# A change to a kernel

A Trainium2 kernel in raw Bass. Each change is traced through the code before it is run; then its result is given, and at the end why.

## The inputs

From the reference program:

~~~python
kernel_name = 'mk_vit_tower_postln_d1_tok_img768_r4_d5e3ba'
~~~

The reference program's inputs, by name, type and shape:

~~~text
x: float32 [64, 3, 96, 96]
L0_tok_W: float32 [192, 768]
L0_tok_b: float32 [192]
L0_attn_w_qkv: float32 [192, 576]
L0_attn_w_proj: float32 [192, 192]
L0_attn_b_proj: float32 [192]
L0_attn_temperature: float32 [12, 1, 1]
L0_ffn_input_ids: int32 [1, 512]
L0_ffn_gate_w: float32 [192, 8]
L0_ffn_gate_bias: float32 [8]
L0_ffn_w1: float32 [8, 192, 768]
L0_ffn_w2: float32 [8, 768, 192]
L0_ffn_w3: float32 [8, 192, 768]
L0_ffn_w1s: float32 [192, 768]
L0_ffn_w2s: float32 [768, 192]
L0_ffn_w3s: float32 [192, 768]
~~~

## The kernel

This version passes the check below. Parts that the changes do not touch are left out, as marked.

~~~python
from contextlib import ExitStack
import numpy as np
import concourse.bass as bass
from concourse import mybir
ALU = mybir.AluOpType
ACT = mybir.ActivationFunctionType
AX = mybir.AxisListType
F32 = mybir.dt.float32
F16 = mybir.dt.float16
I32 = mybir.dt.int32
IMAGES, CHAN, SIDE, PATCH = 64, 3, 96, 16
GRID = SIDE // PATCH
# ... lines 13 to 15 left out
C = 192
# ... lines 17 to 23 left out
G = 8
GT = G * N
GROUPS = IMAGES // G
TM = 96
GTILES = GT // TM
E, I = 8, 768
IC = I // 128
XT = 128
SHT = TOKENS // XT
# ... lines 33 to 41 left out
C2 = C - C1
UPW = 2 * I
DNW = IC * C
STW = 2 * UPW + DNW
TAIL, MAIN, DOWN = 0, UPW, 2 * UPW
MAIN_LO, DOWN_LO = STW, STW + UPW
WF = STW + UPW + DNW
# ... lines 49 to 52 left out
NSC = 5
# ... lines 54 to 62 left out
    return out, at
PAR, PAR_W = _columns([
    ("wtok", KI * C), ("wq", 2 * 2 * RT), ("wk", 2 * 2 * RT), ("wv", 2 * C), ("wproj", 2 * C),
    ("btok", 2), ("bproj", 2), ("wgate", 2 * E), ("temp", TRIPLES), ("gbias", E)])
CON, CON_W = _columns([
    ("ident", 128), ("before", XT), ("eye", N), ("qmask", HH), ("omask", HH), ("rank8", E),
    ("rowid", SHT), ("padid", 1), ("steps", SHT), ("tileno", RTILES), ("upto", E * E), ("below", E * E)])
def build_program(nc, xT, params, consts, w_all, out, xbuf, dbuf, ybuf, rbuf):
    ctx = ExitStack()
    def sb(name, shape, dt=F32):
        return ctx.enter_context(nc.sbuf_tensor(name, shape, dt))
    def sem(name):
        return ctx.enter_context(nc.semaphore(name))
# ... lines 76 to 81 stand in the diff
        wstat = sb("wstat", [128, 4])
        wscale = sb("wscale", [128, 1])
        rscale = sb("rscale", [128, E + 1])
        shc = sb("shc", [128, NSC])
        tile_w = sb("tile_w", [1, RTILES], I32)
        sct = sb("sct", [128, NSC, RTILES])
        ones = sb("ones", [128, 128])
        mhalf = sb("mhalf", [128, 3 * E])
        phalf = sb("phalf", [TM, GTILES * E])
        rl = sb("rl", [TM, 12, GTILES * E])
        rtop = sb("rtop", [TM, 2, GTILES])
        rout = sb("rout", [TM, GTILES, 3, E])
        ones16 = sb("ones16", [128, XT], F16)
# ... lines 95 to 143 left out
        h1 = over("vv", 0, (SHT, HW))
        h1_id = over("vv", 0, (SHT * HW,)).bitcast(I32).rearrange("p (k n) -> p k n", n=HW)[:, :, ROW_ID]
        acc = over("vv", SHT * HW, (SHT, C))
        assert a_at["vv"] == B_FROM and 2 * C + IC * XT <= a_at["vv"] - a_at["kT"]
        assert 2 * WF == SHT * 2 * C * 2
        fin = view(W16[:, WF:3 * WF].bitcast(F32), (SHT, 2, C))
        SE = SHT * E
        def routing(at, *shape):
            return view(par[:, at:at + int(np.prod(shape))], shape)
        R3 = routing(0, SHT, 3, E)
        own_at = 3 * SE
        small_at = 9 * SE
# ... lines 156 to 162 stand in the diff
        def K(name):
            a, b = CON[name]
            return con[:, a:b]
        wtok = P("wtok").rearrange("p (c n) -> p c n", c=KI)
        wq = P("wq").rearrange("p (c t n) -> p c t n", c=2, t=2)
        wk = P("wk").rearrange("p (c t n) -> p c t n", c=2, t=2)
        wv = P("wv").rearrange("p (c n) -> p c n", c=2)
        wproj = P("wproj").rearrange("p (t n) -> p t n", t=2)
        wgate = P("wgate").rearrange("p (c n) -> p c n", c=2)
        ident = K("ident")
        s_par = sem("params_in")
        s_xin = sem("group_in")
# ... lines 175 to 196 left out
        s_pj = sem("proj_done")
        s_var = sem("var_ready")
        s_rstd = sem("rstd_ready")
        s_h1 = sem("h1_ready")
        s_h1o = sem("h1_out")
        s_hTd = sem("h1T_done")
        s_h1T = sem("h1T_ready")
        s_lg = sem("logits_done")
        s_lgr = sem("logits_ready")
        s_ntemp = sem("temperature_mask")
        s_st = sem("stats_ready")
        s_ag = sem("mean_var_ready")
        s_su = sem("sums_ready")
        s_ext = sem("heads_partly_read")
        s_win = [sem(f"weights_in_{x}") for x in ("main", "tail")]
        s_wm = sem("weights_row_squares")
        s_wM = sem("weights_squares")
        s_wst = sem("weights_scale_steps")
        s_ws = sem("weights_scale")
        s_whi = sem("weights_hi")
        s_wlo = sem("weights_lo")
        s_ra = sem("softplus_act")
        s_rg = sem("choice_chain")
        s_rs = sem("sqrt_ready")
        s_rc = sem("choice_ready")
        s_rco = sem("choice_out")
        s_rlast = sem("last_choice_out")
        s_rin = sem("choices_in")
        s_route = sem("routing_chain")
        s_both = sem("both_choices")
# ... lines 227 to 244 left out
        s_yd = sem("y_done")
        s_y = sem("y_read")
        s_yo = [sem(f"y_out{i}") for i in range(2)]
        s_shc = sem("shared_scales")
# ... lines 249 to 262 left out
        def wait_apart(eng, signal, count):
            count = count if isinstance(count, int) else eng.compute_val(count)
            eng.wait_ge(s_par, 32)
            eng.wait_ge(signal, count)
# ... lines 267 to 281 left out
        ZPART = RTILES // (GROUPS - 2)
        BATCHES = [(0, 6), (6, 12), (12, 18)]
        LATE = SHT - 2
        NORMS = [(0, 6), (6, 12), (12, LATE), (LATE, SHT)]
        RUNS = [(0, 0, 9), (0, 9, SHT), (1, 0, 9), (1, 9, SHT)]
        FIN_AT = SH1 + RTILES + 5
        EMBED_AFTER = (2, 5, 8, 11, 13, 15)
        COUNT_AT = 3
        WEIGHTS_AT = COUNT_AT + 2
        STRAIGHT = SH1
        block = ctx.enter_context(nc.Block())
        @block.sync
# ... lines 294 to 304 stand in the diff
                             zero.rearrange("p (o n) -> p o n", o=1).to_broadcast([128, tiles, HW])
                             ).then_inc(s_zfill, 16)
            def store_group(g):
                sp.wait_ge(s_h1, g * GTILES + GTILES)
                sp.dma_start(xbuf[bass.ds(g * GT, GT), :].rearrange("(t p) n -> p t n", p=TM),
                             h1g).then_inc(s_h1o, 16)
            def store_choice(g):
                sp.wait_ge(s_rc, g + 1)
                sp.dma_start(rbuf[bass.ds(g * GT, GT), :].rearrange("(t p) n -> p t n", p=TM),
                             rout[:, :, :, :].rearrange("p t w e -> p t (w e)")).then_inc(s_rco, 16)
            sp.dma_start(par[:, :], params).then_inc(s_par, 16)
            load_group(0)
# ... lines 317 to 341 stand in the diff
            def load_x(row, b):
                for at, a, n in ((0, 0, C1), (C1, C1, C2), (C, C1, C2)):
                    sp.dma_start(xt[:, b, at:at + n], xbuf[bass.ds(row, XT), a:a + n]).then_inc(s_xl[b], 16)
            def load_slots(t, b):
                sp.dma_start(xt[:, b, 0:C], dbuf[bass.ds(t * XT, XT), 0:C]).then_inc(s_xl[b], 16)
                sp.dma_start(xt[:, b, C:2 * C1], dbuf[bass.ds(t * XT, XT), C1:C]).then_inc(s_xl[b], 16)
                sp.dma_start(slot[:, bass.ds(t, 1), :], dbuf[bass.ds(t * XT, XT), C:HW]
                             .rearrange("p (o n) -> p o n", o=1)).then_inc(s_xl[b], 16)
            sp.wait_ge(s_tok, 2 * GROUPS)
# ... lines 351 to 357 stand in the diff
                             ).then_inc(s_h1in[q], 16)
            sp.wait_ge(s_xd, 1)
            load_x(2 * XT, 0)
            store_group(GROUPS - 1)
# ... lines 362 to 369 stand in the diff
            load_h1(0)
            sp.wait_ge(s_xd, 3)
            load_x(4 * XT, 0)
            load_h1(1)
            sp.wait_ge(s_xd, 4)
            load_x(5 * XT, 1)
            load_h1(2)
            def next_x(skipped):
                def body(n, b):
                    sp.wait_ge(s_xd, n - 1)
                    load_x((n - skipped) * XT, b)
                return body
# ... lines 382 to 408 left out
        def _(pe):
            def embed(g, mt):
# ... lines 411 to 415 left out
                def chunk(c):
                    if c == 0:
                        wait()
                    m = pe.matmul(bank[mt][0:HC, 0:GT], wtok[:, c, mt * HC:(mt + 1) * HC], xin[:, c, :],
# ... lines 420 to 423 left out
            def project(g, x):
                if x == 0:
                    pe.wait_ge(s_hT, g * 2 + 2)
                elif not first(g):
                    pe.wait_ge(s_sm, g * 2)
                w, b0 = ((wq, 0), (wk, 6))[x]
                for tp in range(2):
                    for c in range(2):
                        m = pe.matmul(bank[b0 + tp][0:RT, 0:GT], w[0:HC, c, tp, :], hT[:, c, :, 0:N],
                                      start=(c == 0), stop=(c == 1))
                    m.then_inc(s_qk, 1)
            def values(g):
                pe.wait_ge(s_q, g * 2 + 2)
                for half in range(2):
                    for pair in range(2):
                        at = half * 4 + pair * 2
                        for c in range(2):
                            st = hT[:, c, at:at + 2, :].rearrange("p r m -> p (r m)")
                            m = pe.matmul(bank[half][:, pair * C:(pair + 1) * C], st, wv[0:HC, c, :],
                                          start=(c == 0), stop=(c == 1))
                    m.then_inc(s_vd, 1)
            def scores(g, h, between=None):
                if h == 0:
                    pe.wait_ge(s_q, g * 2 + 2)
                    pe.wait_ge(s_k, g * 2 + 2)
                n = 0
                for tp in range(2):
                    for b in range(4):
                        for j in range(2):
                            im, at = h * 4 + b, (tp * 4 + b) * N
                            m = pe.matmul(bank[4 + 2 * h + j][0:ROWS, at:at + N],
                                          qblk[64 * j:64 * j + 48, tp, im, :],
                                          kT[64 * j:64 * j + 48, tp, im * N:(im + 1) * N], start=True, stop=True)
                            n += 1
# ... lines 458 to 464 stand in the diff
                wait_apart(pe, s_pn, g * 2 + h + 1)
                for pair in range(2):
                    for j in range(2):
                        for tp in range(2):
                            at = ((j * 2 + tp) * 2 + pair) * 2
                            src = S[h][:, at:at + 2, :].rearrange("p r m -> p (r m)")
                            m = pe.transpose(bank[2 + pair][:, (tp * 2 + j) * ROWS:(tp * 2 + j + 1) * ROWS],
                                             src, ident[0:ROWS, 0:ROWS])
                    m.then_inc(s_T, 1)
            def heads(g, h):
                pe.wait_ge(s_v, g * 2 + 2)
                if h == 1:
# ... lines 477 to 480 left out
                for r in range(2):
                    for tp in range(2):
                        for pair in range(2):
                            for j in range(2):
# ... lines 485 to 487 left out
                                m = pe.matmul(bank[4 + r][64 * j:64 * j + wide, at:at + ROWS],
# ... lines 489 to 492 left out
            def proj(g):
                pe.wait_ge(s_oT, g * 4 + 4)
                pe.wait_ge(s_h0b, g + 1)
                for t in range(GTILES):
                    o = bank[6 + t // 2][0:TM, (t % 2) * C:(t % 2 + 1) * C]
# ... lines 498 to 504 left out
            def router_T(g, b0=2):
                pe.wait_ge(s_h1, g * GTILES + GTILES)
                for t in range(GTILES):
                    for c in range(2):
                        at = ((t % 2) * 2 + c) * TM
                        m = pe.transpose(bank[b0 + t // 2][0:HC, at:at + TM],
# ... lines 511 to 513 left out
            def router(g, b0=2):
                pe.wait_ge(s_h1T, g * 2 + 2)
                for t in range(GTILES):
                    for c in range(2):
                        m = pe.matmul(bank[b0 + 1][0:TM, 400 + t * E:400 + (t + 1) * E], h1T[:, t, c, :],
                                      wgate[0:HC, c, :], start=(c == 0), stop=(c == 1))
                m.then_inc(s_lg, 1)
            def weights_sum(e, o):
                pe.wait_ge(s_wm, e * 2 + 2)
                for part in range(2):
                    m = pe.matmul(o, ones[:, :], wsq[:, part:part + 1], start=(part == 0), stop=(part == 1),
                                  skip_group_check=True)
                m.then_inc(s_wM, 1)
            def counts(i):
                pe.wait_ge(s_both, 1)
                pe.wait_ge(s_xT, i + 2)
                o = bank[7][:, 2 * XT:2 * XT + SE + E]
# ... lines 531 to 539 left out
            def X(i, b):
# ... lines 541 to 543 left out
                if isinstance(i, int) and i == COUNT_AT + 2:
                    pe.wait_ge(s_cntr, 1)
                for c in range(2):
                    m = pe.transpose(bank[7][:, c * XT:(c + 1) * XT], xt[:, b, c * C1:(c + 1) * C1], ident)
                m.then_inc(s_xd, 1)
            def U(i, b, off):
                pe.wait_ge(s_xT, i + 1)
                for n in range(2):
                    for k in range(2):
                        if not first(i):
                            pe.wait_ge(s_sg if k == 0 else s_up, i * 2 + n - 1)
                        col = k * I + n * (I // 2)
                        parts = ((0, 0, MAIN), (0, 0, MAIN_LO), (1, 0, MAIN), (0, 1, TAIL), (1, 1, TAIL))
                        for z, (lo, tail, at) in enumerate(parts):
                            m = pe.matmul(bank[2 * k + n][:, 0:I // 2], xT16[:, b, lo, tail, :],
                                          W16[:, bass.ds(off + at + col, I // 2)],
                                          start=(z == 0), stop=(z == len(parts) - 1))
                        m.then_inc(s_ud, 1)
            def H(i):
                for q in range(2):
                    pe.wait_ge(s_h, i * 2 + q + 1)
                    for c in range(3):
# ... lines 566 to 577 stand in the diff
                                      start=(ic == 0 and z == 0), stop=(ic == IC - 1 and z == 2))
                m.then_inc(s_yd, 1)
            def shared(i):
# ... lines 581 to 587 stand in the diff
                    X(i + 1, 1 - b)
# ... lines 589 to 595 stand in the diff
                put = embed(0, mt)
                for c in range(KI):
# ... lines 598 to 603 stand in the diff
                if not start:
                    router_T(g - 1)
                scores(g, 1, None if last else embed(g + 1, 1))
                if not start:
                    router(g - 1)
                    pe.wait_ge(s_lgr, g)
                probsT(g, 0)
                if not last:
                    project(g + 1, 0)
                heads(g, 0)
                probsT(g, 1)
                if not last:
                    project(g + 1, 1)
                heads(g, 1)
                if not last:
                    values(g + 1)
                    pe.wait_ge(s_k, g * 2 + 4)
                else:
                    X(0, 0)
                    pe.wait_ge(s_xT, 1)
                proj(g)
            group(0, start=True)
            with pe.Fori(1, GROUPS - 1) as g:
                group(g)
            group(GROUPS - 1, last=True)
            U(0, 0, 0)
            router_T(GROUPS - 1, 4)
            X(1, 1)
# ... lines 632 to 638 stand in the diff
            step(SH1, 0, shared, expert_of)
            tiles_from(pe, SH1 + 1, SH2, lambda i, b: step(i, b, expert_of, expert_of))
            step(SH2, SH2 % 2, expert_of, shared)
            tiles_from(pe, SH2 + 1, ALLT - 1, lambda i, b: step(i, b, shared, shared))
            step(ALLT - 1, (ALLT - 1) % 2, shared, shared, more=False)
            H(ALLT - 1)
            D(ALLT - 1, 0)
        @block.scalar
        def _(act):
            AC = nc.scalar
            def hT_out(g):
                if not first(g):
                    act.wait_ge(s_h0b, g)
                for mt in range(2):
                    act.wait_ge(s_tok, g * 2 + mt + 1)
                    AC.activation(hT[:, mt, :, 0:N], bank[mt][0:HC, 0:GT].rearrange("p (b n) -> p b n", b=G),
                                  ACT.Identity, bias=P("btok")[0:HC, mt:mt + 1]).then_inc(s_hT, 1)
            def k_out(g):
                for tp in range(2):
                    act.wait_ge(s_qk, g * 4 + 3 + tp)
                    AC.copy(kT[:, tp, :], bank[6 + tp][0:RT, 0:GT]).then_inc(s_k, 1)
            def v_out(g):
                for half in range(2):
                    act.wait_ge(s_vd, g * 2 + half + 1)
                    AC.copy(vv[:, half * 2:half * 2 + 2, :],
                            bank[half][:, 0:2 * C].rearrange("p (a n) -> p a n", a=2)).then_inc(s_v, 1)
            def exps(g, h):
                act.wait_ge(s_sub, g * 2 + h + 1)
                AC.activation(S[h][:, :, 0:N], S[h][:, :, 0:N], ACT.Exp).then_inc(s_ex, 1)
            def probsT_out(g, h):
                for pair in range(2):
                    act.wait_ge(s_T, g * 4 + h * 2 + pair + 1)
                    AC.copy(PT[h][:, pair, :], bank[2 + pair][:, 0:TRIPLES * ROWS]).then_inc(s_PT, 1)
            def h1T_out(g, b0=2):
                act.wait_ge(s_hTd, g * 2 + 1)
                AC.copy(h1T[:, 0:2, :, :], bank[b0][0:HC, 0:4 * TM]
                        .rearrange("p (t c n) -> p t c n", t=2, c=2)).then_inc(s_h1T, 1)
                act.wait_ge(s_hTd, g * 2 + 2)
                AC.copy(h1T[:, 2, :, :], bank[b0 + 1][0:HC, 0:2 * TM]
                        .rearrange("p (c n) -> p c n", c=2)).then_inc(s_h1T, 1)
            def logits_out(g, b0=2):
                act.wait_ge(s_lg, g + 1)
                if not first(g):
                    act.wait_ge(s_rc, g)
                src = bank[b0 + 1][0:TM, 400:400 + GTILES * E]
                AC.activation(rl[:, 1, :], src, ACT.Abs).then_inc(s_ra, 1)
                AC.copy(rl[:, 0, :], src).then_inc(s_lgr, 1)
                act.wait_ge(s_ra, g * 3 + 1)
                AC.activation(rl[:, 2, :], rl[:, 1, :], ACT.Exp, scale=-1.0).then_inc(s_ra, 1)
# ... lines 688 to 709 stand in the diff
                    logits_out(g - 1)
                exps(g, 1)
# ... lines 712 to 723 stand in the diff
                return sct[:, c, bass.ds(i - SH1, 1)]
            def x_hi(i, b):
                act.wait_ge(s_xd, i + 1)
                AC.activation(xT16[:, b, 0, :, :], bank[7][:, 0:2 * XT].rearrange("p (c n) -> p c n", c=2),
                              ACT.Copy, scale=XS).then_inc(s_xh, 1)
            def silu(i, col):
                for n in range(2):
                    if not first(i):
                        act.wait_ge(s_h, i * 2 + n - 1)
                    wait_apart(act, s_ud, i * 4 + 2 * n + 1)
                    AC.activation(sg[:, n * (I // 2):(n + 1) * (I // 2)], bank[n][:, 0:I // 2], ACT.Silu,
                                  scale=col).then_inc(s_sg, 1)
            def h_hi(i, col):
                for q in range(2):
                    wait_apart(act, s_hd, i * 2 + q + 1)
                    AC.activation(hhT[:, 0, q * 3:q * 3 + 3, :], bank[4 + q][:, 0:3 * XT]
                                  .rearrange("p (c n) -> p c n", c=3), ACT.Copy, scale=col).then_inc(s_hhi, 1)
            def y_out(i, b, reused=True):
# ... lines 742 to 744 left out
                wait_apart(act, s_yd, i + 1)
                AC.activation(yy[:, b, :], bank[6][:, 0:C], ACT.Copy,
                              scale=slot_ys[:, bass.ds(i - SH1, 1)]).then_inc(s_y, 1)
            def final_norm(q):
                lo, hi = NORMS[q]
                act.wait_ge(s_fnm, q + 1)
                for k in range(lo, hi):
                    m = AC.activation(acc[:, k, :], acc[:, k, :], ACT.Identity, scale=frs[:, k:k + 1],
                                      bias=fnm[:, k:k + 1])
                m.then_inc(s_fn, 1)
            def step(i, b, prev, cur, more=True):
                h_hi(i - 1, scale(i - 1, H_S) if prev else shc[:, H_S:H_S + 1])
                if more:
                    x_hi(i + 1, 1 - b)
# ... lines 759 to 768 stand in the diff
                group(g)
            group(GROUPS - 1, last=True)
            x_hi(0, 0)
            act.wait_ge(s_shc, 1)
            silu(0, shc[:, SILU_S:SILU_S + 1])
            h1T_out(GROUPS - 1, 4)
            x_hi(1, 1)
            logits_out(GROUPS - 1, 4)
            h_hi(0, shc[:, H_S:H_S + 1])
            softplus_ln(GROUPS - 1)
# ... lines 779 to 788 stand in the diff
            for i in (SH1 + 1, SH1 + 2):
                step(i, i % 2, True, True)
                y_out(i - 1, (i - 1) % 2, reused=False)
            def routed(i, b):
                step(i, b, True, True)
                y_out(i - 1, 1 - b)
            tiles_from(act, SH1 + 3, SH2, routed)
            step(SH2, SH2 % 2, True, False)
            y_out(SH2 - 1, (SH2 - 1) % 2)
            tiles_from(act, SH2 + 1, ALLT - 1, lambda i, b: step(i, b, False, False))
            step(ALLT - 1, (ALLT - 1) % 2, False, False, more=False)
            h_hi(ALLT - 1, shc[:, H_S:H_S + 1])
# ... lines 801 to 803 left out
        def _(dve):
            V = nc.vector
            def q_out(g):
                for tp in range(2):
                    dve.wait_ge(s_qk, g * 4 + 1 + tp)
                    src = bank[tp][0:RT, 0:GT].rearrange("p (b o n) -> p b o n", b=G, o=1).to_broadcast([RT, G, HH, N])
# ... lines 810 to 812 left out
            def mask_max(g, h):
                dve.wait_ge(s_S, g * 2 + h + 1)
                s = S[h][:, :, 0:N]
                for j in range(2):
                    m = V.tensor_tensor(S[h][:, j * 8:j * 8 + 8, 0:N].rearrange("p (t b) m -> p t b m", t=2),
                                        bank[4 + 2 * h + j][0:ROWS, 0:8 * N].rearrange("p (t b m) -> p t b m", t=2, b=4),
# ... lines 819 to 831 left out
            def heads_out(g, h, between=lambda: None):
                for r in range(2):
                    dve.wait_ge(s_O, g * 4 + h * 2 + r + 1)
                for k in range(HH):
                    for r in range(2):
                        src = bank[4 + r][0:RT, 0:4 * ROWS].rearrange("p (t a x) -> p t a x", t=2, a=2)[:, :, :, k * N:(k + 1) * N]
# ... lines 838 to 847 left out
            def norm(g, between):
                for t in range(GTILES):
                    dve.wait_ge(s_pj, g * GTILES + min(2 * (t // 2) + 2, GTILES))
                    V.bn_stats(stats[:, t, :], bank[6 + t // 2][0:TM, (t % 2) * C:(t % 2 + 1) * C]).then_inc(s_st, 1)
# ... lines 852 to 863 left out
                for t in range(GTILES):
                    V.tensor_scalar(h1g[:, t, :], bank[6 + t // 2][0:TM, (t % 2) * C:(t % 2 + 1) * C],
                                    mv[:, t, 0:1], rstd[:, t:t + 1], ALU.subtract, ALU.mult).then_inc(s_h1, 1)
            def choice(g):
# ... lines 868 to 870 left out
                def step(ins):
                    n[0] += 1
                    ins.then_inc(s_rg, 1)
# ... lines 874 to 930 left out
                        m.then_inc(s_rc, 1)
                assert n[0] == ROUTE_G
            def weights_scale(e, total):
                dve.wait_ge(s_wM, e + 1)
                V.tensor_scalar(wstat[:, 0:1], total, 2.0 ** -120, None, ALU.max).then_inc(s_wst, 1)
                dve.wait_ge(s_wst, e * 4 + 1)
                V.tensor_scalar(wstat[:, 1:2].bitcast(I32), wstat[:, 0:1].bitcast(I32), 1, 0x3F800000,
                                ALU.logical_shift_right, ALU.bitwise_and).then_inc(s_wst, 1)
                dve.wait_ge(s_wst, e * 4 + 2)
                V.tensor_scalar(wstat[:, 2:3], wstat[:, 1:2], 2.0 ** 64, None, ALU.mult).then_inc(s_wst, 1)
                dve.wait_ge(s_wst, e * 4 + 3)
                V.tensor_copy(rscale[:, bass.ds(e, 1)], wstat[:, 2:3])
# ... lines 943 to 957 stand in the diff
                V.tensor_scalar(cols(CLIP_HI), q, LIMIT * XS * WS, None, ALU.mult)
                V.tensor_scalar(cols(CLIP_LO), q, -LIMIT * XS * WS, None, ALU.mult)
                V.tensor_scalar(cols(H_S), r, HS / (XS * WS), None, ALU.mult)
                V.tensor_scalar(cols(Y_S), r, 1.0 / (HS * WS), None, ALU.mult).then_inc(done, 1)
            def group(g, start=False, last=False):
                steps = iter(()) if start else choice(g - 1)
                def between(count=1):
# ... lines 965 to 982 stand in the diff
                    x_lo(0, 0)
                norm(g, between)
                between(ROUTE_G)
            def scale(i, c):
                return sct[:, c, bass.ds(i - SH1, 1)]
            def x_lo(i, b):
                dve.wait_ge(s_xh, i + 1)
                V.scalar_tensor_tensor(out=xT16[:, b, 1, :, :], in0=bank[7][:, 0:2 * XT].rearrange("p (c n) -> p c n", c=2),
                                       scalar=XS, in1=xT16[:, b, 0, :, :], op0=ALU.mult, op1=ALU.subtract).then_inc(s_xT, 1)
            def h_lo(i, col):
                for q in range(2):
                    dve.wait_ge(s_hhi, i * 2 + q + 1)
                    V.scalar_tensor_tensor(out=hhT[:, 1, q * 3:q * 3 + 3, :], in0=bank[4 + q][:, 0:3 * XT]
# ... lines 996 to 998 left out
            def up_h(i, hi, lo):
                for n in range(2):
                    part = slice(n * (I // 2), (n + 1) * (I // 2))
                    dve.wait_ge(s_ud, i * 4 + 2 * n + 2)
                    V.tensor_scalar(up[:, part], bank[2 + n][:, 0:I // 2], hi, lo, ALU.min, ALU.max).then_inc(s_up, 1)
# ... lines 1004 to 1009 left out
            def y_add(i, t):
                dve.wait_ge(s_yd, i + 1)
                V.scalar_tensor_tensor(out=acc[:, bass.ds(t, 1), :].rearrange("p o n -> p (o n)"), in0=bank[6][:, 0:C],
                                       scalar=shc[:, Y_S:Y_S + 1],
                                       in1=h1[:, bass.ds(t, 1), 0:C].rearrange("p o n -> p (o n)"),
                                       op0=ALU.mult, op1=ALU.add).then_inc(s_y, 1)
            def step(i, b, prev, cur, more=True, aside=None):
                h_lo(i - 1, scale(i - 1, H_S) if prev else shc[:, H_S:H_S + 1])
                if more:
                    x_lo(i + 1, 1 - b)
                if aside:
                    aside()
                if cur:
                    up_h(i, scale(i, CLIP_HI), scale(i, CLIP_LO))
                else:
                    up_h(i, shc[:, CLIP_HI:CLIP_HI + 1], shc[:, CLIP_LO:CLIP_LO + 1])
            dve.wait_ge(s_par, 32)
            V.tensor_copy(before16[:, :], K("before"))
            V.tensor_scalar(ntemp, P("temp")[0:ROWS], -1.0, None, ALU.mult).then_inc(s_ntemp, 1)
            dve.wait_ge(s_ntemp, 1)
            for tp in range(2):
                for j in range(2):
                    t = 2 * tp + j
                    V.tensor_scalar(tmask[:, j, tp, :], K("eye")[0:ROWS], ntemp[:, t:t + 1], 1.0,
                                    ALU.mult, ALU.add).then_inc(s_ntemp, 1)
# ... lines 1035 to 1042 stand in the diff
            n = [0]
            def link(ins, wait=True):
                n[0] += 1
                ins.then_inc(s_route, 1)
                if wait:
                    dve.wait_ge(s_route, n[0])
            flat = lambda i: routing(3 * SE + i * SE, SE)
            cube = lambda i: routing(3 * SE + i * SE, SHT, E)
            over_k = lambda v: v.rearrange("p (o e) -> p o e", o=1).to_broadcast([XT, SHT, E])
            chosen = [R3[:, :, c, :] for c in range(2)]
            score = R3[:, :, 2, :]
            ends, nt, base = (routing(small_at + i * E, E) for i in range(3))
            posf = [routing(small_at + 3 * E + i * SHT, SHT) for i in range(2)]
# ... lines 1056 to 1059 left out
            def positions():
                dve.wait_ge(s_cnt, 1)
                rows = routing(3 * SE, SHT + 1, E)
                V.tensor_copy(rows.rearrange("p k e -> p (k e)"), bank[7][:, 2 * XT:2 * XT + SE + E]).then_inc(s_cntr, 1)
                dve.wait_ge(s_cntr, 1)
                count = rows[:, SHT, :]
                ge, sq = cube(2).rearrange("p k e -> p (k e)").rearrange("p (e s) -> p e s", e=E), routing(3 * SE + 3 * SE, E, E)
                link(V.tensor_tensor(ge, count.rearrange("p (e o) -> p e o", o=1).to_broadcast([XT, E, SHT]),
# ... lines 1068 to 1080 left out
            def tile_tables():
# ... lines 1082 to 1092 left out
                link(V.tensor_scalar(r[0:1], idx[0:1], float(WF), float(WF), ALU.mult, ALU.add))
# ... lines 1094 to 1100 left out
                scale_columns(lambda c: sct[:, c, :], r, q, s_pos)
# ... lines 1102 to 1113 left out
            CLIPS = shc[:, CLIP_HI:CLIP_HI + 1], shc[:, CLIP_LO:CLIP_LO + 1]
            up_h(0, *CLIPS)
            x_lo(1, 1)
            steps = choice(GROUPS - 1)
            def choose(count):
                for _ in range(count):
                    next(steps, None)
            step(1, 1, False, False, aside=lambda: choose(ROUTE_GS))
            dve.wait_ge(s_h1in[0], 16)
            y_add(0, 0)
            step(2, 0, False, False, aside=lambda: choose(ROUTE_G))
            y_add(1, 1)
            for i in range(3, STRAIGHT):
                if i == 6:
                    for q in (1, 2):
                        dve.wait_ge(s_h1in[q], 16)
                step(i, i % 2, False, False)
                if i == COUNT_AT:
# ... lines 1132 to 1146 stand in the diff
                y_add(i - 1, i - 1)
            tiles_from(dve, STRAIGHT, SH1, shared)
            dve.wait_ge(s_pos, 2)
            step(SH1, 0, False, True)
            y_add(SH1 - 1, SH1 - 1)
            tiles_from(dve, SH1 + 1, SH2, lambda i, b: step(i, b, True, True))
            def finish(q):
                lo, hi = NORMS[q]
                rows = acc[:, lo:hi, :]
                if hi < SHT:
                    dve.wait_ge(s_y01, q + 1)
                    V.tensor_tensor(rows, rows, fin[:, lo:hi, 0, :], ALU.add).then_inc(s_fa, 1)
# ... lines 1159 to 1180 left out
            for i in range(SH2, ALLT):
                step(i, i % 2, i == SH2, False, more=(i < ALLT - 1))
                if i > SH2:
                    if i - 1 - RTILES == LATE:
                        dve.wait_ge(s_hy, 1)
                    y_add(i - 1, i - 1 - RTILES)
                if i == ALLT - 1:
                    finish(0)
            h_lo(ALLT - 1, shc[:, H_S:H_S + 1])
            finish(1)
            mean_rstd(0)
            y_add(ALLT - 1, SHT - 1)
# ... lines 1193 to 1198 left out
        def _(pool):
# ... lines 1200 to 1230 left out
            def group(g, start=False, last=False):
                normalise(g, 0)
                normalise(g, 1)
                if not start:
                    scores_sqrt(g - 1)
                pool.wait_ge(s_var, g + 1)
                PO.tensor_tensor(rstd, veps, mhalf[0:TM, 0:GTILES], ALU.pow).then_inc(s_rstd, 1)
                if not last:
                    h0b_out(g + 1)
            h0b_out(0)
            group(0, start=True)
            group(1)
            with pool.Fori(2, GROUPS - 1) as g:
                group(g)
            group(GROUPS - 1, last=True)
            scores_sqrt(GROUPS - 1)
            pool.wait_ge(s_rc, GROUPS)
            PO.dma_start(rbuf[(GROUPS - 1) * GT:TOKENS, :].rearrange("(t p) n -> p t n", p=TM),
                         rout[:, :, :, :].rearrange("p t w e -> p t (w e)")).then_inc(s_rlast, 16)
            pool.wait_ge(s_rlast, 16)
            pool.wait_ge(s_rco, 16 * (GROUPS - 1))
            pool.wait_ge(s_pj, GROUPS * GTILES)
# ... lines 1253 to 1256 left out
            pool.wait_ge(s_zfill, 16 * (GROUPS - 1))
            pool.wait_ge(s_wgt, 1)
            pool.wait_ge(s_pos, 1)
            def dispatch(r):
                c, lo, hi = RUNS[r]
                for k in range(lo, hi):
                    PO.indirect_dma_start(dbuf[:, :], bass.IndirectOffsetOnAxis(ap=pos[:, c, k:k + 1], axis=0),
# ... lines 1264 to 1276 left out
            def store_slots(t):
# ... lines 1278 to 1280 left out
                PO.indirect_dma_start(ybuf[:, :], bass.IndirectOffsetOnAxis(ap=slot[:, t, 0:1].bitcast(I32), axis=0),
# ... lines 1282 to 1322 left out
def kernel(x, L0_tok_W, L0_tok_b, L0_attn_w_qkv, L0_attn_w_proj, L0_attn_b_proj, L0_attn_temperature,
# ... lines 1324 to 1365 left out
    tail = np.concatenate([w_up[:, C1:], w_up[:, C1:]], 1)
    down = w2.reshape(E + 1, IC, 128, C).transpose(0, 2, 1, 3).reshape(E + 1, 128, DNW)
    arrays = {
        "xT": patches.reshape(KI, 128, TOKENS), "params": params, "consts": consts,
        "w_all": np.concatenate([tail, w_up[:, :C1], down], 2)}
# ... lines 1371 to 1382 left out
~~~

## The check

Each version is built for the chip and then run in the instruction-level simulator with its race detector on. The run must end, and the outputs must be finite and agree with the reference within bounds. A version can fail by a data race, a semaphore race, a deadlock, NaN or inf, wrong values, a read of memory that it has not written, or a refusal by the build. The simulator fills memory that was never written with NaN and refuses most reads of bytes that still belong to an earlier tile.

## Change 1, to the kernel above

~~~diff
--- before.py
+++ after.py
@@ -76,6 +76,7 @@
     with ctx:
         W16 = sb("W16", [128, (E + 1) * WF], F16)
         stage = sb("stage", [128, STW])
+        stage_1 = W16[:, (E - 1) * WF:(E + 1) * WF].bitcast(F32)[:, 0:STW]
         par = sb("par", [128, PAR_W])
         con = sb("con", [128, CON_W])
         wsq = sb("wsq", [128, 2])
@@ -156,7 +157,6 @@
         assert small_at + 3 * RTILES + 2 * SHT + 5 * E <= PAR["btok"][0] and RTILES * E <= 3 * SE
         bank = [ctx.enter_context(nc.psum_tensor(f"bank{i}", [128, 512], F32)) for i in range(8)]
         wtotal = bank[5][:, 500:501]
-        wtotal_last = bank[6][:, 256:257]
         def P(name):
             a, b = PAR[name]
             return par[:, a:b]
@@ -294,11 +294,11 @@
         def _(sp):
             def load_group(g):
                 sp.dma_start(xin, xT[:, :, bass.ds(g * GT, GT)].rearrange("c p n -> p c n")).then_inc(s_xin, 16)
-            def load_main(e):
-                sp.dma_start(stage[:, MAIN:STW], w_all[bass.ds(e, 1), :, MAIN:STW]
+            def load_main(e, staged=stage):
+                sp.dma_start(staged[:, MAIN:STW], w_all[bass.ds(e, 1), :, MAIN:STW]
                              .rearrange("o p n -> p (o n)")).then_inc(s_win[0], 16)
-            def load_tail(e):
-                sp.dma_start(stage[:, TAIL:MAIN], w_all[bass.ds(e, 1), :, TAIL:MAIN]
+            def load_tail(e, staged=stage):
+                sp.dma_start(staged[:, TAIL:MAIN], w_all[bass.ds(e, 1), :, TAIL:MAIN]
                              .rearrange("o p n -> p (o n)")).then_inc(s_win[1], 16)
             def zero_rows(tile, tiles):
                 sp.dma_start(dbuf[bass.ds(tile * XT, tiles * XT), :].rearrange("(t p) n -> p t n", p=128),
@@ -317,25 +317,31 @@
             sp.dma_start(con[:, :], consts).then_inc(s_par, 16)
             load_main(0)
             load_tail(0)
+            load_main(1, stage_1)
+            load_tail(1, stage_1)
             sp.wait_ge(s_tok, 2)
             load_group(1)
+            sp.wait_ge(s_wlo, 1)
+            load_main(2)
+            sp.wait_ge(s_wlo, 2)
+            load_tail(2)
             sp.wait_ge(s_pad, 1)
             zero_rows(ZPART * (GROUPS - 2), RTILES - ZPART * (GROUPS - 2))
-            def group(g, load=True, choice=True, store=True, tail=True):
+            def group(g, load=True, choice=True, store=True, weights=True):
                 if load:
                     sp.wait_ge(s_tok, g * 2 + 4)
                     load_group(g + 2)
-                wait_apart(sp, s_wlo, g * 2 + 1)
-                load_main(g + 1)
-                if tail:
-                    wait_apart(sp, s_wlo, g * 2 + 2)
-                    load_tail(g + 1)
+                if weights:
+                    wait_apart(sp, s_wlo, g * 2 + 3)
+                    load_main(g + 2)
+                    wait_apart(sp, s_wlo, g * 2 + 4)
+                    load_tail(g + 2)
                 if choice:
                     zero_rows((g - 1) * ZPART, ZPART)
                     store_choice(g - 1)
                 if store:
                     store_group(g)
-            group(0, choice=False)
+            group(0, choice=False, weights=False)
             with sp.Fori(1, GROUPS - 2) as g:
                 group(g)
             group(GROUPS - 2, load=False)
@@ -351,7 +357,6 @@
             sp.wait_ge(s_h1o, 16 * (GROUPS - 1))
             load_x(0, 0)
             load_x(XT, 1)
-            group(GROUPS - 1, load=False, store=False, choice=False, tail=False)
             def load_h1(q):
                 lo, hi = BATCHES[q]
                 sp.dma_start(h1[:, lo:hi, 0:C], xbuf[lo * XT:hi * XT, :].rearrange("(k p) n -> p k n", p=XT)
@@ -362,8 +367,6 @@
             store_choice(GROUPS - 2)
             sp.wait_ge(s_xd, 2)
             load_x(3 * XT, 1)
-            sp.wait_ge(s_wlo, 2 * GROUPS)
-            load_tail(GROUPS)
             sp.wait_ge(s_h1o, 16 * GROUPS)
             sp.wait_ge(s_lgr, GROUPS)
             sp.wait_ge(s_pj, GROUPS * GTILES)
@@ -458,7 +461,7 @@
                             if n == 16:
                                 m.then_inc(s_S, 1)
                             if h == 0 and n == 14:
-                                weights_sum(g, wtotal)
+                                weights_sum(g + 1, wtotal)
                             if between and n in EMBED_AFTER:
                                 between(EMBED_AFTER.index(n))
             def probsT(g, h):
@@ -566,12 +569,10 @@
                         ic = q * 3 + c
                         m = pe.transpose(bank[4 + q][:, c * XT:(c + 1) * XT], hh[:, ic * 128:(ic + 1) * 128], ident)
                     m.then_inc(s_hd, 1)
-            def D(i, off, summing=False):
+            def D(i, off):
                 pe.wait_ge(s_hlo, i * 2 + 2)
                 if not first(i):
                     pe.wait_ge(s_y, i)
-                if summing:
-                    weights_sum(E, wtotal_last)
                 for ic in range(IC):
                     for z, (lo, at) in enumerate(((0, DOWN), (0, DOWN_LO), (1, DOWN))):
                         m = pe.matmul(bank[6][:, 0:C], hhT[:, lo, ic, :], W16[:, bass.ds(off + at + ic * C, C)],
@@ -581,7 +582,7 @@
                 return 0
             def expert_of(i):
                 return pe.value_load(tile_w[0:1, bass.ds(i - SH1, 1)], min_val=0, max_val=E * WF)
-            def step(i, b, prev, cur, more=True, counting=False, summing=False):
+            def step(i, b, prev, cur, more=True, counting=False):
                 prev, cur = prev(i - 1), cur(i)
                 H(i - 1)
                 if more:
@@ -589,7 +590,7 @@
                 U(i, b, cur)
                 if counting:
                     counts(i)
-                D(i - 1, prev, summing)
+                D(i - 1, prev)
             pe.wait_ge(s_par, 32)
             pe.wait_ge(s_zero, 1)
             for mt in range(2):
@@ -598,6 +599,7 @@
                     put(c)
             project(0, 0)
             project(0, 1)
+            weights_sum(0, wtotal)
             values(0)
             def group(g, start=False, last=False):
                 scores(g, 0, None if last else embed(g + 1, 0))
@@ -632,7 +634,7 @@
             router(GROUPS - 1, 4)
             pe.wait_ge(s_lgr, GROUPS)
             for i in range(1, COUNT_AT + 2):
-                step(i, i % 2, shared, shared, counting=(i == COUNT_AT), summing=(i == COUNT_AT + 1))
+                step(i, i % 2, shared, shared, counting=(i == COUNT_AT))
             tiles_from(pe, COUNT_AT + 2, SH1, lambda i, b: step(i, b, shared, shared))
             pe.wait_ge(s_pos, 2)
             pe.wait_ge(s_wlo, 2 * (E + 1))
@@ -688,22 +690,23 @@
             def softplus_ln(g):
                 act.wait_ge(s_ra, g * 3 + 2)
                 AC.activation(rl[:, 3, :], rl[:, 2, :], ACT.Ln, bias=ones[0:TM, 0:1]).then_inc(s_ra, 1)
-            def weights_hi(e, parts=(0, 1)):
+            def weights_hi(e, parts=(0, 1), staged=stage):
                 wait_apart(act, s_ws, e + 1)
                 for part in parts:
                     a, b = ((MAIN, STW), (TAIL, MAIN))[part]
-                    AC.activation(W16[:, bass.ds(e * WF + a, b - a)], stage[:, a:b], ACT.Copy,
+                    AC.activation(W16[:, bass.ds(e * WF + a, b - a)], staged[:, a:b], ACT.Copy,
                                   scale=wscale[:, 0:1]).then_inc(s_whi, 1)
-            def weights_squares(e):
+            def weights_squares(e, staged=stage):
                 for i, (a, b) in enumerate(((MAIN, STW), (TAIL, MAIN))):
                     wait_apart(act, s_win[i], e * 16 + 16)
-                    AC.activation(W16[:, bass.ds(e * WF + a, b - a)], stage[:, a:b], ACT.Square,
+                    AC.activation(W16[:, bass.ds(e * WF + a, b - a)], staged[:, a:b], ACT.Square,
                                   accum_out=wsq[:, i:i + 1]).then_inc(s_wm, 1)
             def group(g, start=False, last=False):
+                staged = stage_1 if start else stage
                 exps(g, 0)
                 if not start:
                     h1T_out(g - 1)
-                weights_hi(g, (0,))
+                weights_hi(g + 1, (0,), staged)
                 if not last:
                     hT_out(g + 1)
                 if not start:
@@ -712,12 +715,12 @@
                 probsT_out(g, 0)
                 if not start:
                     softplus_ln(g - 1)
-                weights_hi(g, (1,))
+                weights_hi(g + 1, (1,), staged)
                 probsT_out(g, 1)
                 if not last:
                     k_out(g + 1)
                     v_out(g + 1)
-                    weights_squares(g + 1)
+                    weights_squares(g + 2)
             def scale(i, c):
                 if isinstance(i, int) and (i < SH1 or i >= SH2):
                     return shc[:, c:c + 1]
@@ -759,10 +762,12 @@
                 silu(i, scale(i, SILU_S) if cur else shc[:, SILU_S:SILU_S + 1])
             act.wait_ge(s_par, 32)
             act.wait_ge(s_zero, 1)
+            weights_squares(0)
             hT_out(0)
             k_out(0)
+            weights_hi(0)
             v_out(0)
-            weights_squares(0)
+            weights_squares(1, stage_1)
             group(0, start=True)
             group(1)
             with act.Fori(2, GROUPS - 1) as g:
@@ -779,10 +784,7 @@
             x_hi(2, 0)
             silu(1, shc[:, SILU_S:SILU_S + 1])
             for i in range(2, WEIGHTS_AT):
-                if i == COUNT_AT:
-                    weights_squares(E)
                 step(i, i % 2, False, False)
-            weights_hi(E)
             tiles_from(act, WEIGHTS_AT, SH1, lambda i, b: step(i, b, False, False))
             act.wait_ge(s_pos, 2)
             step(SH1, 0, False, True)
@@ -943,15 +945,15 @@
                 V.reciprocal(wstat[:, 3:4], wstat[:, 2:3]).then_inc(s_wst, 1)
                 dve.wait_ge(s_wst, e * 4 + 4)
                 V.tensor_scalar(wscale[:, 0:1], wstat[:, 3:4], WS, None, ALU.mult).then_inc(s_ws, 1)
-            def weights_lo_main(e):
+            def weights_lo_main(e, staged=stage):
                 dve.wait_ge(s_whi, e * 2 + 1)
-                V.scalar_tensor_tensor(out=W16[:, bass.ds(e * WF + STW, UPW + DNW)], in0=stage[:, MAIN:STW],
+                V.scalar_tensor_tensor(out=W16[:, bass.ds(e * WF + STW, UPW + DNW)], in0=staged[:, MAIN:STW],
                                        scalar=wscale[:, 0:1], in1=W16[:, bass.ds(e * WF + MAIN, UPW + DNW)],
                                        op0=ALU.mult, op1=ALU.subtract).then_inc(s_wlo, 1)
-            def weights_lo_tail(e):
+            def weights_lo_tail(e, staged=stage):
                 dve.wait_ge(s_whi, e * 2 + 2)
                 tail = W16[C2:128, bass.ds(e * WF + TAIL, UPW)]
-                V.scalar_tensor_tensor(out=tail, in0=stage[C2:128, TAIL:MAIN], scalar=wscale[C2:128, 0:1], in1=tail,
+                V.scalar_tensor_tensor(out=tail, in0=staged[C2:128, TAIL:MAIN], scalar=wscale[C2:128, 0:1], in1=tail,
                                        op0=ALU.mult, op1=ALU.subtract).then_inc(s_wlo, 1)
             def scale_columns(cols, r, q, done):
                 V.tensor_scalar(cols(SILU_S), r, 1.0 / (XS * WS), None, ALU.mult)
@@ -965,18 +967,18 @@
                     for _ in range(count):
                         next(steps, None)
                 mask_max(g, 0)
-                weights_scale(g, wtotal)
+                weights_scale(g + 1, wtotal)
                 sums(g, 0)
                 mask_max(g, 1)
                 sums(g, 1)
-                weights_lo_main(g)
+                weights_lo_main(g + 1, stage_1 if start else stage)
                 between(2)
                 heads_out(g, 0)
                 between()
                 if not last:
                     q_out(g + 1)
                 between(2)
-                weights_lo_tail(g)
+                weights_lo_tail(g + 1, stage_1 if start else stage)
                 between(4)
                 heads_out(g, 1)
                 if last:
@@ -1035,8 +1037,11 @@
             dve.wait_ge(s_ntemp, 5)
             dve.wait_ge(s_zero, 1)
             q_out(0)
+            weights_scale(0, wtotal)
+            scale_columns(lambda c: shc[:, c:c + 1], wstat[:, 2:3], wstat[:, 3:4], s_shc)
+            weights_lo_main(0)
+            weights_lo_tail(0)
             group(0, start=True)
-            scale_columns(lambda c: shc[:, c:c + 1], wstat[:, 2:3], wstat[:, 3:4], s_shc)
             with dve.Fori(1, GROUPS - 1) as g:
                 group(g)
             group(GROUPS - 1, last=True)
@@ -1132,15 +1137,8 @@
                     both_choices()
                     weights_of_choices()
                     positions()
+                y_add(i - 1, i - 1)
                 if i == COUNT_AT + 1:
-                    dve.wait_ge(s_yd, i)
-                    weights_scale(E, wtotal_last)
-                y_add(i - 1, i - 1)
-                if i == COUNT_AT + 2:
-                    weights_lo_main(E)
-                elif i == COUNT_AT + 3:
-                    weights_lo_tail(E)
-                elif i == COUNT_AT + 4:
                     tile_tables()
             def shared(i, b):
                 step(i, b, False, False)
~~~

### Trace

1. Hunks in diff order.
- `stage_1`: fp32 view of W16 columns from `(E - 1) * WF`, width `STW`.
- `wtotal_last` (bank 6, column 256) is removed; every total now uses `wtotal`, bank 5 column 500.
- `load_main` and `load_tail` take `staged`.
- sync: loads of 1 into `stage_1` directly after loads of 0, loads of 2 after `s_wlo` 1 and 2, `group` loads g + 2, later loads of E are dropped. Semaphores `s_win[0]`, `s_win[1]`, `s_wlo`.
- tensor: `weights_sum(g + 1)` in `scores`, new `weights_sum(0, wtotal)` after `project(0, 1)`, `summing` removed from `D` and `step`.
- scalar: squares(0) first, `weights_hi(0)`, squares(1) from `stage_1`, hi(g + 1), squares(g + 2), the E calls removed. `s_wm`, `s_whi`, `s_ws`.
- vector: scale(0), `scale_columns`, lo(0) ahead of group 0, then scale and lo for g + 1, the late E calls removed. `s_wst`, `s_ws`, `s_wlo`, `s_shc`.

2. Size and place of `stage_1`. UPW = 2*768 = 1536, IC = 6, DNW = 6*192 = 1152, STW = 3072 + 1152 = 4224, WF = 4224 + 2688 = 6912. The slice holds 2*6912 fp16, so 6912 fp32, and takes 4224. It covers fp16 columns 48384 to 56832: expert 7's region and the first 1536 columns of expert 8's. Its start is 96768 bytes into W16, a multiple of 4, so it is aligned. No memory is added.

3. Is `stage_1` overwritten while in use? The first shown writer of region 7 is `weights_squares(7)` in group 5. It waits for `s_win` 128, whose last load is issued after `wait_apart(sp, s_wlo, g * 2 + 3)` with g = 5, so 13. The reads of `stage_1` by `weights_lo_main(1)` and `weights_lo_tail(1)` are increments 3 and 4. Region 1 (6912 to 13824) does not touch it. Closed by that wait. Other aliases of W16 in left-out lines cannot be judged.

4. Counts of `s_wlo`. Weight e gives 2e + 1 (main) and 2e + 2 (tail). The load of 2 reuses `stage` after 1 and 2, weight 0's values. For g = 1, load 3 waits for 5 and 6, weight 2's. For g = 6, load 8 waits for 15 and 16, weight 7's. The final total is 18, and tensor waits for `2 * (E + 1)` = 18. Squares run 0, 1, then 2 to 8 for g = 0 to 6; hi and scale run 0, then 1 to 8. All counts close.

5. Deadlock at the start? Scalar: squares(0) needs `s_win` 16, then `hT_out(0)`, `k_out(0)`, then hi(0), which needs `s_ws` 1. Vector: `q_out(0)`, then scale(0), which needs `s_wM` 1. Tensor: both projects, then the sum, which needs `s_wm` 2, already given by squares(0). No cycle: tensor then waits for `s_q` 2, which vector gives before scale(0). Sync waits for `s_tok` 2, then `s_wlo` 1 and 2, all before group 0. It closes.

6. Now the weight-load semaphores. The lines in order on sync are `load_main(0)`, `load_tail(0)`, `load_main(1, stage_1)`, `load_tail(1, stage_1)`, with no wait between. Both main loads end in `.then_inc(s_win[0], 16)`, both tail loads in `.then_inc(s_win[1], 16)`. Scalar waits with `wait_apart(act, s_win[i], e * 16 + 16)`, for e = 0 a value of 16.
Can 16 be reached without load 0 complete? The Trainium skill, on why a DMA increments its semaphore by 16, says each engine adds its own +1 as its share lands, and that two DMAs in flight on one semaphore can fill the count before the first has landed. The same queue does not help: its DMA page says completion is not FIFO per issuing engine. With 12 increments from load 0 and 4 from load 1, the wait passes while part of `stage` is still being written.

7. Does anything else hold the wait apart? `wait_apart` adds only `eng.wait_ge(s_par, 32)`, and the params and consts DMAs say nothing about weight loads. Before the change, load 1 was issued only after `s_wlo` 1, which follows scalar's wait for load 0, so one load per semaphore was in flight. The printed code elsewhere keeps in-flight loads apart: `s_xl[b]`, `s_h1in[q]`; `s_zfill` and `s_rco` are waited at a total of all their increments. Here the wait is for the first of two. The suspicion stands, in all schedules, since both loads are issued unconditionally.

8. The same for e = 1: the wait for 32 on `s_win[0]` can include increments of `load_main(2)`. That load is issued after `s_wlo` 1, which proves only that the wait for 16 was passed, not that load 1 has landed. A second instance. For e = 2 onward, load 3 needs `s_wlo` 5, which follows squares(2) having waited for 48, so only one is in flight.

9. `wsq` and `wscale` reuse. squares(1) writes `wsq` after hi(0), which waited for `s_ws` 1, after tensor's sum(0). scale(1) writes `wscale` after `s_wM` 2, which follows squares(1), behind hi(0) on the scalar queue; lo(0) is earlier on vector and is covered by vector's own waits on `s_wst` in scale(1). sum(1) writes `wtotal` after `s_wm` 4, behind the same chain, so vector's read of total 0 is done. These close.

10. Bank 5 with the new early total. `weights_scale(0, wtotal)` reads bank 5 after `s_wM` 1. Tensor goes on to `values(0)` (banks 0 and 1), then `scores(0, 0)`, which writes `bank[4 + 2 * h + j]`, bank 5 for j = 1. Its waits are `s_q` 2 and `s_k` 2; `s_q` is raised by `q_out(0)`, before the total is read, and `s_k` by scalar. Nothing printed orders the read before that write. Within a group the read sits behind `mask_max(g, 0)`, which waits for `s_S`, so there it is safe. The bytes differ (column 500 against columns below 8*36 = 288), so this is a bank conflict only. On a chip it is unlikely in time, because `values(0)` separates them, but it is possible. The skill's PSUM page asks for guards by bank and quadrant.

11. Vector operands: `scale_columns` reads `wstat[:, 2:3]` and `wstat[:, 3:4]` after `s_wst` 4, already waited inside `weights_scale(0)`. It writes `shc` before scale(1) rewrites `wstat`, and vector's own waits on `s_wst` in scale(1) cover its reads. `rscale` has its entries for all nine weights before `tile_tables`, since scale(8) ran in the last group. These close.

12. Weighing. The arithmetic, buffer life and liveness hold. The semaphore fault of step 6 is met first, at scalar's first wait for `s_win[0]` at 16, and rests on two unordered loads present in every schedule. The bank 5 matter of step 10 comes later. The forecast is a refusal by the race detector for a wait that increments of different DMAs can meet.

Verdict before the run: it fails with a semaphore race (chance of passing: 6 in 100).

### Result

The version failed with a semaphore race.

~~~text
SemaphoreRace: Activation (I-2832) waits for semaphore $138 weights_in_main >= 16, which can be met by SP (I-55) (incremented it to 16) and also by SP (I-57) (incremented it to 32): on hardware the wait may pass after either.
~~~

## Trying a fix

Steps 6 and 8 found this. The message's I-55 and I-57 are the sync queue's main loads of weights 0 and 1, raising $138 `weights_in_main` to 16 and 32; the scalar queue waits for 16. The repair below orders each later load after the earlier one's full count, on both semaphores, including loads 1 and 2. Step 10's bank 5 overlap is also closed.

~~~diff
--- before.py
+++ after.py
@@ -318,11 +318,15 @@
             load_main(0)
             load_tail(0)
+            sp.wait_ge(s_win[0], 16)
             load_main(1, stage_1)
+            sp.wait_ge(s_win[1], 16)
             load_tail(1, stage_1)
             sp.wait_ge(s_tok, 2)
             load_group(1)
             sp.wait_ge(s_wlo, 1)
+            sp.wait_ge(s_win[0], 32)
             load_main(2)
             sp.wait_ge(s_wlo, 2)
+            sp.wait_ge(s_win[1], 32)
             load_tail(2)
             sp.wait_ge(s_pad, 1)
@@ -602,4 +606,5 @@
             weights_sum(0, wtotal)
             values(0)
+            pe.wait_ge(s_wst, 1)
             def group(g, start=False, last=False):
                 scores(g, 0, None if last else embed(g + 1, 0))
~~~

Increments to 32 now follow the full 16, and increments to 48 follow the full 32, so neither scalar wait can be met by a later load. Load 3 already follows the wait for 48. The tensor wait for `s_wst` 1 needs only total 0, summed earlier on that queue, so no cycle arises. What remains is a left-out alias of the columns under `stage_1`, or a left-out dependence of the earlier `tile_tables`; both are moderate risks. Chance of passing: 77 in 100.

The patched version passed the check.

The run confirms that the loads' waits and the new tensor wait pass together; it was not run on a chip. The patch cures the fault: each `s_win` wait counts landed loads only. It gives up the overlap of loads 0 and 1 of the same part, where a second pair of semaphores, with the scalar waits recounted, could keep both in flight. The `s_wst` wait orders the bank 5 read before `scores(0, 0)`, but no run tested that hunk alone.

## Why change 1 failed

The deciding rule is the Trainium skill's on DMA increments: the engines post their increments separately, and completion is not FIFO per issuing engine. For DMA increments, a wait is safe from an uncounted increment only if that increment is ordered after the wait or after the increments it counted. Before the change, the `s_wlo` wait ahead of `load_main(g + 1)` supplied that order. By the skill a chip is exposed too: the squares could read part of `stage` before it lands (not run).

The trace in hindsight. Steps 6, 7 and 8 decided it, and they hold: loads issued with no order between them, and waits at less than the combined total. The first run confirms only the pair on `weights_in_main`. The tail pair and step 8's second instance were not reported; the patched version orders them as well.

Step 10's bank 5 doubt was not tested by either run: the first stopped at the semaphore race, and the patched version already had the `s_wst` wait. Its "unlikely in time" was an estimate.

To carry over. When a prefetch is issued earlier so that two DMAs can be in flight, check whether they share a semaphore that is waited on at less than their combined total. Also recheck the PSUM bank of any total whose read moves ahead of the wait that guarded it.
